# A change to a kernel

A Trainium2 kernel in raw Bass. Each change is traced through the code before it is run; then its result is given, and at the end why.

## The inputs

From the reference program:

~~~python
kernel_name = 'mk_seq_postln_d1_jaxref_r8_bbe017'
_drawn_inputs = setup_inputs
def setup_inputs(seed: int=0):
    np.random.seed(seed)
    _w = jnp.asarray
    def _L0_attn_setup():
        import jax, jax.numpy as jnp
        import numpy as np
        B, L, D_IN, D_OUT, H = (4, 256, 128, 128, 16)
        DH = D_OUT // H
        EPS = 1e-06
        def _rmsnorm(x, w):
            var = jnp.mean(jnp.square(x), axis=-1, keepdims=True)
            return x * jax.lax.rsqrt(var + EPS) * w
        key = jax.random.key(seed)
        ks = jax.random.split(key, 12)
        s_in = 1.0 / np.sqrt(D_IN)
        s_out = 1.0 / np.sqrt(D_OUT)
        return {'x': jax.random.normal(ks[0], (B, L, D_IN), jnp.float32), 'Wq': jax.random.normal(ks[1], (D_OUT, D_IN), jnp.float32) * s_in, 'Wk': jax.random.normal(ks[2], (D_OUT, D_IN), jnp.float32) * s_in, 'Wv': jax.random.normal(ks[3], (D_OUT, D_IN), jnp.float32) * s_in, 'Wg': jax.random.normal(ks[4], (D_OUT, D_IN), jnp.float32) * s_in, 'Wb': jax.random.normal(ks[5], (D_OUT, D_IN), jnp.float32) * s_in, 'Wa': jax.random.normal(ks[6], (H, D_IN), jnp.float32) * s_in, 'dt_bias': jnp.ones((H,), jnp.float32), 'A_log': jnp.log(jax.random.uniform(ks[7], (H,), jnp.float32, 0.001, 16.0)), 'norm_w': jnp.ones((DH,), jnp.float32), 'Wo': jax.random.normal(ks[8], (D_OUT, D_OUT), jnp.float32) * s_out, 'bo': jnp.zeros((D_OUT,), jnp.float32)}
    _L0_attn_in = _L0_attn_setup()
    def _L0_ffn_setup():
        import jax, jax.numpy as jnp
        import numpy as np
        S, B, H, I, E = (64, 2, 128, 352, 8)
        key = jax.random.key(seed)
        ks = jax.random.split(key, 5)
        return {'hidden_states': jax.random.normal(ks[0], (S, B, H), dtype=jnp.float32), 'router_w': jax.random.normal(ks[1], (E, H), dtype=jnp.float32) * 0.02, 'gate_w': jax.random.normal(ks[2], (E, I, H), dtype=jnp.float32) * 0.02, 'up_w': jax.random.normal(ks[3], (E, I, H), dtype=jnp.float32) * 0.02, 'down_w': jax.random.normal(ks[4], (E, H, I), dtype=jnp.float32) * 0.02}
    _L0_ffn_in = _L0_ffn_setup()
    _d = {'L0_attn_x': _L0_attn_in['x'], 'L0_attn_Wq': _L0_attn_in['Wq'], 'L0_attn_Wk': _L0_attn_in['Wk'], 'L0_attn_Wv': _L0_attn_in['Wv'], 'L0_attn_Wg': _L0_attn_in['Wg'], 'L0_attn_Wb': _L0_attn_in['Wb'], 'L0_attn_Wa': _L0_attn_in['Wa'], 'L0_attn_dt_bias': _L0_attn_in['dt_bias'], 'L0_attn_A_log': _L0_attn_in['A_log'], 'L0_attn_norm_w': _L0_attn_in['norm_w'], 'L0_attn_Wo': _L0_attn_in['Wo'], 'L0_attn_bo': _L0_attn_in['bo'], 'L0_ffn_router_w': _L0_ffn_in['router_w'], 'L0_ffn_gate_w': _L0_ffn_in['gate_w'], 'L0_ffn_up_w': _L0_ffn_in['up_w'], 'L0_ffn_down_w': _L0_ffn_in['down_w']}
    _x0 = _d['L0_attn_x']
    _d['L0_attn_x'] = jax.random.normal(jax.random.fold_in(jax.random.key(seed), 1), (16, 512, 128), dtype=_x0.dtype)
    del _x0
    return _d
def setup_inputs(seed=0):
    import zlib
    import numpy as np
    out = dict(_drawn_inputs(seed))
    spreads = {'L0_attn_dt_bias': (1.0, 0.6), 'L0_attn_norm_w': (1.0, 0.2), 'L0_attn_bo': (0.0, 0.1)}
    factors = {'L0_ffn_router_w': 6.232,
     'L0_ffn_gate_w': 5.903,
     'L0_ffn_up_w': 5.862,
     'L0_ffn_down_w': 5.863}
    for name, (base, spread) in spreads.items():
        noise = np.random.default_rng([zlib.crc32(name.encode()), seed]).standard_normal(out[name].shape)
        drawn = base * np.exp(spread * noise) if base else spread * noise
        out[name] = jnp.asarray(drawn.astype(out[name].dtype))
    for name, factor in factors.items():
        out[name] = (out[name] * factor).astype(out[name].dtype)
    return out
~~~

## The kernel

This version passes the check below. Parts that the changes do not touch are left out, as marked.

~~~python
from contextlib import ExitStack
import concourse.bass as bass
from concourse import mybir
F32 = mybir.dt.float32
I32 = mybir.dt.int32
ALU = mybir.AluOpType
ACT = mybir.ActivationFunctionType
AX = mybir.AxisListType.X
P = 128
NB, L, D = 16, 512, 128
H, DH = 16, 8
T, C = 32, 4
NW, NCH = L // T, T // C
WN = NB * T
NN = NB * NCH
TW = WN // P
NT = NW * TW
E, I = 8, 352
# ... lines 19 to 30 left out
def block_kernel(nc, t):
    ctx = ExitStack()
    with ctx:
# ... lines 34 to 97 left out
        decays = two_a("decays", [P, 2, 9, NCH])
# ... lines 99 to 104 left out
        upd = sa("upd", [P, DH * 2 * DH, C + 1])
        x_res = sa("x_res", [P, WN])
        gate = [sa(f"gate{n}", [P, WN]) for n in range(5)]
        q_gam = two_a("q_gam", [P, NCH, DH, 2, C])
        q_norm = [sa(f"q_norm{n}", [P, 2 * T]) for n in range(3)]
        qkd = two_a("qkd", [P, 160])
        s_keep = [sa(f"s_keep{n}", [P, DH, DH * 2]) for n in range(4)]
        d_keep = two_a("d_keep", [P, DH * 2, C, NCH])
# ... lines 113 to 123 left out
        chain_ps, y_ps, post_ps = pb[0:2], pb[2:4], pb[4]
        pre_ps = psum[:, 5:8, :]
        d_last = pre_ps[:, 0, :].rearrange("p (n j c) -> p n j c", j=C, c=NCH)
# ... lines 127 to 131 left out
        s_kld, s_qld, s_vld, s_bld, s_zld, s_yld = (sem(f"s_{n}ld") for n in "kqvbzy")
# ... lines 133 to 147 left out
        res2 += [sb(f"res2_{n}", [P, D + 1]) for n in range(TA, NV)]
        rows_out = [sb(f"rows_out{n}", [P, D]) for n in range(NO)]
        side = pre_ps[:, 2, :]
# ... lines 151 to 158 stand in the diff
        s_xs, s_scat = [sem(f"s_xs{n}") for n in range(NR)], [sem(f"s_scat{n}") for n in range(NO)]
        s_w = [sem(f"s_w{n}") for n in range(NG)]
        s_wpad, s_wmean, s_wdown = sem("s_wpad"), sem("s_wmean"), sem("s_wdown")
# ... lines 162 to 175 left out
        def count_of(r):
            bank = post_ps if r < NW - 4 else pre_ps[:, 1, :] if r == NW - 4 else side
            return bank[:, 0:(TW + 1) * E]
# ... lines 179 to 181 left out
        def table_a(eng, k):
# ... lines 183 to 187 left out
            over_s = lambda x: x.unsqueeze(1).to_broadcast([1, TA, E])
            steps = iota_t[:, 0:TA].unsqueeze(2).to_broadcast([1, TA, E])
# ... lines 190 to 201 left out
            if k == 4:
                ins = v.tensor_tensor_scan(ends, ones[0:1, 0:E], whole, 0.0, ALU.mult, ALU.add)
            if k == 5:
                ins = v.tensor_tensor(past, over_s(ends), steps, ALU.is_le)
            if k == 6:
                ins = v.tensor_reduce(expert_f[:, 0:TA], past, AX, ALU.add)
            if k == 7:
                ins = v.tensor_reduce(expert_ps, past, AX, ALU.add)
            if k == 8:
                ins = v.tensor_scalar(coef[:, :], whole, -float(P), float(REGION), ALU.mult, ALU.add)
            if k == 9:
                ins = v.tensor_tensor(past, past, over_s(coef[:, :]), ALU.mult)
            if k == 10:
                ins = v.tensor_reduce(row, past, AX, ALU.add)
            if k == 11:
                ins = v.scalar_tensor_tensor(row, iota_t[:, 0:TA], float(P), row, ALU.mult, ALU.add)
            if k == 12:
                ins = v.scalar_tensor_tensor(row_expert[0][:, 0:TA], row, float(E), expert_f[:, 0:TA], ALU.mult, ALU.add)
# ... lines 220 to 226 left out
        def table_b(eng, first, last):
# ... lines 228 to 231 left out
            over_s = lambda x: x.unsqueeze(1).to_broadcast([1, SB, E])
            for k in range(first, last):
# ... lines 234 to 239 left out
                if k == 2:
                    ins = v.scalar_tensor_tensor(tiles_i[:, :], counts, float(P - 1), region_at[0:1, :], ALU.add, ALU.subtract)
# ... lines 242 to 277 left out
        def after(eng, s, tile):
# ... lines 279 to 364 left out
        def expert_act(eng, step):
            A = nc.scalar.activation
            tile = step + 3
            if tile < NF:
                after(eng, s_xturn, tile)
                after(eng, s_up, tile - NX)
                A(xs_t[tile % NX][:, :], turn_ps(tile)[:, 0:P], ACT.Copy).then_inc(s_xt, 1)
# ... lines 372 to 383 left out
        last = mid[-1]
# ... lines 385 to 414 left out
        def finish_act(eng):
            def norm(tile):
# ... lines 417 to 423 left out
                nc.scalar.activation(rows_out[tile % NO][:, :], res2[tile % NV][:, 0:D], ACT.Copy,
                                     scale=rstd2[:, tile:tile + 1]).then_inc(s_norm, 1)
# ... lines 426 to 485 left out
        def centre_down(eng):
# ... lines 487 to 489 left out
            v.tensor_reduce(down_mean, w_down, AX, ALU.add).then_inc(s_wmean, 1)
# ... lines 491 to 506 left out
        s_prod, s_read, s_mix, s_delta, s_upd, s_state = (
            sem(f"s_{n}") for n in ("k_prod", "k_sum", "mix", "delta", "upd", "state"))
# ... lines 509 to 518 left out
            def step(self, label, win, ins):
                if self.dry:
                    self.steps.at[label, win] = len(self.steps.at) + 1
                else:
                    ins().then_inc(self.steps.sem, 1)
            def wait(self, steps, label, win):
                if not self.dry and (label, win) in steps.at:
                    self.eng.wait_ge(steps.sem, steps.at[label, win])
# ... lines 527 to 529 left out
            def wait_chunks(self, s, n):
                if not self.dry and n > 0:
                    self.eng.wait_ge(s, n)
        def pe_body(b):
# ... lines 534 to 555 left out
            def start_up():
# ... lines 557 to 586 left out
                b.wait(act, "k_ln", 0)
# ... lines 588 to 616 left out
            def residual(win):
                bank = post_of(win)
# ... lines 619 to 631 left out
                if win == NW - 2:
                    b.wait(act, "kq_s", NW - 1)
                    b.wait(dve, "before", NW - 4)
# ... lines 635 to 639 left out
            def attention(win):
                bank = post_of(win)
# ... lines 642 to 692 left out
            if b.last:
# ... lines 694 to 697 left out
                b.wait(pool, "y_prod2", p)
# ... lines 699 to 717 left out
            if b.tail:
                b.wait(dve, "y_next", p)
                late_chunks("y1_7", 7, 8)
                b.wait(dve, "y_prod2", p)
# ... lines 722 to 741 left out
                b.wait(dve, "before", NW - 3)
# ... lines 743 to 748 left out
                b.wait(dve, "before", NW - 2)
# ... lines 750 to 752 left out
            if b.load:
                b.wait_dma(s_xct[a % 2], a // 2 + 1)
                b.wait(act, "k_ln", a - 1)
# ... lines 756 to 764 left out
            if b.load and b.chain and w:
# ... lines 766 to 772 left out
            if b.post:
                b.wait(pool, "q_prod7", p)
                y_chunks(p, 1)
                b.wait(pool, "y_prod2", p)
                y_deltas()
            if b.load:
# ... lines 779 to 788 left out
            if b.route:
                count(w - 3)
            if b.pre:
# ... lines 792 to 796 left out
            if b.load:
# ... lines 798 to 805 left out
            if b.chain:
# ... lines 807 to 811 left out
                turn(o)
                router(o)
# ... lines 814 to 831 stand in the diff
                    return
                b.wait_chunks(s_read, 2 * (pair - 1))
                b.wait_dma(s_vld, win + 1)
                at = 2 * (pair % 2)
                b.step(f"fill{m}", win, lambda: A(prod[:, at:at + 2, :, DH],
                                                  v_h[win % 3][:, :, 2 * m:2 * m + 2].rearrange("p n c -> p c n"), ACT.Copy))
# ... lines 838 to 842 left out
            def y_root():
# ... lines 844 to 846 left out
                b.step("y_r0", p, lambda: A(y_rms[:, :], sums, ACT.Ln, scale=1.0 / DH))
                b.wait(act, "y_r0", p)
                b.step("y_r1", p, lambda: A(y_rms[:, :], y_rms[:, :], ACT.Exp, scale=-0.5))
            def softplus(win):
# ... lines 851 to 856 left out
                b.step("z_exp", win, lambda: A(z_log[:, :], z_log[:, :], ACT.Exp, scale=-1.0))
                b.wait(act, "z_exp", win)
                b.step("z_ln", win, lambda: A(z_log[:, :], z_log[:, :], ACT.Ln, bias=1.0))
            def decay_of(win):
                al = a_h[win % 2][:, :, :, :]
                b.wait(pool, "z_sum", win)
# ... lines 863 to 869 stand in the diff
                b.wait_dma(s_qld, win + 1)
                b.wait(pe, "kkqk", win - 1 if win > 1 else None)
                b.step("q_sq", win, lambda: A(kkqk[:, :, 192:256] if win else y_sq[:, :, :],
                                              q_h[win % 2][:, :, :, :, :].rearrange("p d b j c -> p d (b j c)"), ACT.Square))
            def q_ends(win):
                b.wait(pool, "q_prod7", win - 2)
                b.step("q_raw", win, lambda: A(q_gam[win % 2][:, 1:NCH, :, :, 0].rearrange("p c d b -> p d b c"),
                                               q_h[win % 2][:, :, :, C - 1, 0:NCH - 1], ACT.Copy))
                to = q_gam[(win + 1) % 2][:, 0, :, :, 0] if win < NW - 1 else q_end[:, :, :]
                b.wait(pool, "q_prod0", win - 1)
                b.step("q_next", win, lambda: A(to, q_h[win % 2][:, :, :, C - 1, NCH - 1], ACT.Copy))
            def solve_ends(win):
# ... lines 882 to 884 left out
                b.step("solve0", win, lambda: A(diag, b_h[win % 2][:, :, :, :], ACT.Copy, scale=-1.0))
# ... lines 886 to 895 left out
            def log_root(win):
                b.step("ln_ln", win, lambda: A(rstd[:, :], var[:, :], ACT.Ln, bias=ln_eps[:, 0:1], scale=1.0 / D))
                b.wait(act, "ln_ln", win)
                b.step("ln_r", win, lambda: A(rstd[:, :], rstd[:, :], ACT.Exp, scale=-0.5))
            def x1(win):
# ... lines 901 to 905 left out
                for i in range(TW):
                    b.step(f"x1_{i}", win, lambda: A(x1_all[:, at + i, 0:D], post_of(win)[:, i * D:(i + 1) * D], ACT.Copy,
                                                     scale=rstd[:, i:i + 1]))
            def x1_turned(win):
                b.wait(pe, "turn", win)
                b.wait(pe, "router", win - 1)
                b.step("x1_ct", win, lambda: A(x1_ct[:, :, :], post_of(win).rearrange("p (i n) -> p i n", i=TW), ACT.Copy))
            def router_logits(win):
                at = win * TW
                b.wait(pe, "router", win)
                b.step("logits", win, lambda: A(logits[:, at:at + TW, :],
                                                post_of(win)[:, 0:TW * E].rearrange("p (i e) -> p i e", i=TW), ACT.Copy))
            def start_up():
# ... lines 919 to 921 left out
                b.step("z_s", 0, lambda: A(z_s[0:H, :], pb[7][0:H, :], ACT.Copy))
                b.wait(pe, "nk", 0)
                b.step("k_ln", 0, lambda: A(k_sq[:, :], chain_ps[1], ACT.Ln))
                b.wait(act, "k_ln", 0)
                b.step("k_r", 0, lambda: A(k_sq[:, :], k_sq[:, :], ACT.Exp, scale=-0.5))
                b.wait(pe, "q", 0)
                b.step("kq_s", 0, lambda: A(kq_s[:, 1, :], pb[6], ACT.Copy))
# ... lines 929 to 933 left out
                b.step("tanh", 0, lambda: A(beta[:, :], y_ps[0], ACT.Tanh, scale=0.5))
                b.wait(act, "tanh", 0)
                b.step("beta", 0, lambda: A(beta[:, :], beta[:, :], ACT.Copy, bias=0.5, scale=0.5))
# ... lines 937 to 942 left out
                b.step("tanh", 1, lambda: A(ctx_t[:, :], y_ps[0], ACT.Tanh, scale=0.5))
# ... lines 944 to 952 left out
                b.step("k_ln", 1, lambda: A(k_sq[:, :], chain_ps[1], ACT.Ln))
                b.wait(act, "k_ln", 1)
                b.step("k_r", 1, lambda: A(k_sq[:, :], k_sq[:, :], ACT.Exp, scale=-0.5))
                if not b.dry:
                    b.eng.wait_ge(s_neg_a, 2)
                decay_of(0)
# ... lines 959 to 961 left out
                b.step("kq_s", 1, lambda: A(kq_s[:, :, :], pre_ps[:, 0:2, :], ACT.Copy))
                b.wait(act, "tanh", 1)
                b.wait_dma(s_bst, 1)
                b.step("beta", 1, lambda: A(beta[:, :], ctx_t[:, :], ACT.Copy, bias=0.5, scale=0.5))
# ... lines 966 to 968 left out
                fill(0)
                softplus(1)
            if b.start:
# ... lines 972 to 1000 stand in the diff
                y_square()
                y_root()
# ... lines 1003 to 1007 left out
                b.step("ln_ln", p, lambda: A(rstd[:, :], var[:, :], ACT.Copy, bias=LN_EPS, scale=1.0 / D))
# ... lines 1009 to 1013 left out
                x1_turned(p)
                if not b.dry:
# ... lines 1016 to 1022 stand in the diff
                b.wait(pe, "g", a)
                b.wait(pool, "ctx", a - 5)
# ... lines 1025 to 1030 stand in the diff
                b.wait(act, "tanh", a)
                b.step("beta", a, lambda: A(beta[:, :], beta[:, :], ACT.Copy, bias=0.5, scale=0.5))
# ... lines 1033 to 1084 stand in the diff
        def pool_body(b):
            w, a, n, p, o = b.win, b.ahead, b.near, b.prv, b.old
            tt = nc.gpsimd.tensor_tensor
            def mul(label, win, out, x, y, op=ALU.mult):
                b.step(label, win, lambda: tt(out, x, y, op))
            def q_times_s(win, c):
                g = win * NCH + c
                b.wait(act, f"s_keep{c}", win)
                if c % 4 == 0:
                    b.wait(pe, f"y{c // 4}", win - 1)
# ... lines 1095 to 1100 stand in the diff
                s = s_keep[g % 4][:, :, :].rearrange("p d (e b) -> p d e b", b=2).unsqueeze(4).to_broadcast(shape)
                q = q_gam[win % 2][:, c, :, :, :].unsqueeze(2).to_broadcast(shape)
                at = c * C % (T // 2)
# ... lines 1104 to 1108 left out
            def decay_powers(win):
                al, dk = a_h[win % 2], decays[win % 2]
# ... lines 1111 to 1115 left out
                mul("gam3", win, dk[:, :, 3, :], dk[:, :, 6, :], dk[:, :, 1, :])
# ... lines 1117 to 1129 left out
            def y_lags():
                b.wait(act, f"d_keep{NCH - 1}", p)
# ... lines 1132 to 1134 left out
                for d in range(C - 1):
                    size = (C - 1 - d) * NCH
                    shape = [P, DH, 2, size]
                    mul(f"y_prod{d}", p, y_prod[:, at:at + DH * 2 * size].rearrange("p (e b n) -> p e b n", e=DH, b=2),
                        d_keep[p % 2][:, :, 0:C - 1 - d, :].rearrange("p (e b) j c -> p e b (j c)", b=2),
                        qkd[p % 2][:, from_q:from_q + 2 * size].rearrange("p (b n) -> p b n", b=2).unsqueeze(1)
                        .to_broadcast(shape))
# ... lines 1142 to 1149 left out
            def start_up():
                al, dk = a_h[0], decays[0]
                kh, qh = k_h[0], q_h[0]
                b.wait(act, "z_ln", 0)
                mul("z_sum", 0, z_relu[:, :], z_relu[:, :], z_log[:, :], ALU.add)
# ... lines 1155 to 1160 left out
                b.wait(pool, "gam3", 0)
                gam = dk[:, :, 0:4, :].unsqueeze(1).to_broadcast([P, DH, 2, C, NCH])
                end = dk[:, :, 5:9, :].unsqueeze(2).to_broadcast([P, 2, DH, C, NCH])
# ... lines 1164 to 1170 left out
                mul("q_gam", 0, q_gam[0][:, :, :, :, 1:C].rearrange("p c d b j -> p d b j c"), qh[:, :, :, 0:C - 1, :],
# ... lines 1172 to 1174 left out
                mul("z_sum", 1, z_relu[:, :], z_relu[:, :], z_log[:, :], ALU.add)
# ... lines 1176 to 1199 left out
            if b.tail:
# ... lines 1201 to 1205 left out
                mul("ln_r", p, rstd[:, :], rstd[:, :], minus_half[:, :].to_broadcast([P, TW]), ALU.pow)
# ... lines 1207 to 1213 left out
            al, dk = a_h[n % 2], decays[n % 2]
            kh, qh = k_h[n % 2], q_h[n % 2]
            if b.pre:
# ... lines 1217 to 1223 left out
                        kh[:, :, :, 0:C - d, :].rearrange("p d b j c -> p d b (j c)"))
                    at += 2 * size
            if b.chain:
# ... lines 1227 to 1233 stand in the diff
            if b.chain:
                q_times_s(w, 1)
                sort(0, 4)
            if b.out:
                context(o)
            if b.pre:
                gam = dk[:, :, 0:4, :].unsqueeze(1).to_broadcast([P, DH, 2, C, NCH])
                end = dk[:, :, 5:9, :].unsqueeze(2).to_broadcast([P, 2, DH, C, NCH])
                b.wait(act, "decay_ends", n)
# ... lines 1243 to 1249 stand in the diff
                    gam[:, :, :, 0:C - 1, :])
            if b.chain:
                q_times_s(w, 2)
                sort(1, 4)
                q_times_s(w, 3)
            if b.pre:
# ... lines 1256 to 1258 left out
                for d, u in ((1, u1), (2, u2), (3, u3)):
                    size = (C - d) * NCH
                    mul(f"u{d}", n, u[:, :, :, :].rearrange("p (e b) j c -> p e b (j c)", b=2),
                        bh[:, :, d:C, :].rearrange("p (e b) j c -> p e b (j c)", b=2),
                        kkd[:, at:at + 2 * size].rearrange("p (b n) -> p b n", b=2).unsqueeze(1)
                        .to_broadcast([P, DH, 2, size]))
                    at += 2 * size
            if b.chain:
                q_times_s(w, 4)
                sort(2, 4)
            if b.load:
                b.wait(act, "k_r", a)
                mul("k_n", a, kq_s[:, 0, :], kq_s[:, 0, :], k_sq[:, :])
            if b.pre:
# ... lines 1273 to 1284 left out
            if b.chain:
                q_times_s(w, 5)
                sort(3, 4)
            if b.pre:
# ... lines 1289 to 1294 left out
            if b.chain:
                q_times_s(w, 6)
            if b.load:
                b.wait(act, "z_ln", a)
                mul("z_sum", a, z_relu[:, :], z_relu[:, :], z_log[:, :], ALU.add)
        def dve_body(b):
            w, a, n, p, o = b.win, b.ahead, b.near, b.prv, b.old
            v = nc.vector
            ps, al, dk, qd = pre_ps[:, 2, :], a_h[n % 2], decays[n % 2], qkd[n % 2]
# ... lines 1304 to 1307 left out
            def y_n_part(i, parts=1):
                b.step(f"y_n{i + parts - 1}", p, lambda: v.tensor_tensor(
                    y_n[:, i:i + parts, :], y_ps[p % 2][:, i * 2 * T:(i + parts) * 2 * T].rearrange("p (e n) -> p e n", e=parts),
                    y_rms[:, :].unsqueeze(1).to_broadcast([P, parts, 2 * T]), ALU.mult))
# ... lines 1312 to 1316 left out
            def qkd_part(d, win=n):
                to, at = qkd[win % 2], (0, 48, 80)[d]
                al_w, dk_w = a_h[win % 2], decays[win % 2]
                if d == 0:
                    b.step("qkd0", win, lambda: v.tensor_copy(to[:, 0:48], ps[:, 96:144]))
                else:
                    over = al_w[:, :, 1:C - 1, :] if d == 1 else dk_w[:, :, 4:5, :]
                    b.step(f"qkd{d}", win, lambda: v.tensor_tensor(q_lag(to, at, d), q_lag(ps, 96 + at, d), over, ALU.mult))
# ... lines 1325 to 1328 left out
            def y_next_part():
                b.wait(pool, "q_prod0", w)
                b.wait(pe, "y", p)
                b.step("y_next", p, lambda: v.tensor_reduce(
                    y_ps[p % 2].rearrange("p (n t) -> p n t", t=T)[:, :, T - 1],
                    q_prod[0][:, :, :, 0].rearrange("p d n -> p n d"), AX, ALU.add))
            def route_part(r, k):
                cand_r, before_r, top_r, place_r = (cand, before, top, place_f) if r < NW - 3 else (
                    tail_cand, tail_before, tail_top, tail_place)
                over_t = lambda x: x.unsqueeze(2).to_broadcast([P, TW, E])
                over_e = lambda x: x.unsqueeze(1).to_broadcast([P, TW, E])
                part_logits = logits[:, r * TW:(r + 1) * TW, :]
                hot = one_hot[:, 0:TW, :]
                if k == 0:
                    b.wait(act, "logits", r)
                    b.step("top", r, lambda: v.tensor_reduce(top_r, part_logits, AX, ALU.max))
                if k == 1:
                    b.wait(dve, "top", r)
                    b.step("best", r, lambda: v.tensor_tensor(cand_r, part_logits, over_t(top_r), ALU.is_equal))
                if k == 2:
                    b.wait(dve, "best", r)
                    b.step("cand", r, lambda: v.scalar_tensor_tensor(cand_r, cand_r, -float(E),
                                                                     over_e(iota_e[:, :]), ALU.mult, ALU.add))
                if k == 3:
                    b.wait(dve, "cand", r)
                    b.step("first", r, lambda: v.tensor_reduce(low[:, :], cand_r, AX, ALU.min))
                if k == 4:
                    b.wait(dve, "first", r)
                    b.step("one_hot", r, lambda: v.tensor_tensor(hot, cand_r, over_t(low[:, :]), ALU.is_equal))
                if k == 5:
                    b.wait(pe, "count", r)
                    b.wait(dve, "ends", r - 1)
                    b.step("before", r, lambda: v.tensor_tensor(
                        before_r, count_of(r)[:, 0:TW * E].rearrange("p (t e) -> p t e", e=E),
                        over_e(end_of(r)[:, :]), ALU.add))
                if k == 6:
                    b.step("ends", r, lambda: v.tensor_tensor(end_of(r + 1)[:, :], count_of(r)[:, TW * E:(TW + 1) * E],
                                                              end_of(r)[:, :], ALU.add))
                if k == 7:
                    b.wait(dve, "before", r)
                    b.step("mine", r, lambda: v.tensor_tensor(before_r, before_r, hot, ALU.mult))
                if k == 8:
                    b.wait(dve, "mine", r)
                    b.step("place_f", r, lambda: v.tensor_reduce(place_r, before_r, AX, ALU.add))
                if k == 9:
                    b.wait(dve, "place_f", r)
                    b.step("place", r, lambda: v.tensor_copy(place[:, r * TW:(r + 1) * TW], place_r))
            def start_up():
# ... lines 1377 to 1400 left out
                b.wait(pool, "gam3", 0)
# ... lines 1402 to 1406 left out
                for d in range(1, C):
                    mul(f"kkd{d}", lag(kkd_ps, lag_at[d], d), lag(chain_ps[0][:, 256:352], lag_at[d], d),
                        (a_h[0][:, :, 1:4, :], decays[0][:, :, 4:7:2, :], decays[0][:, :, 5:6, :])[d - 1])
                b.wait_dma(s_bld, 1)
                for label, d, u in (("u1", 1, u1_ps), ("u1_s", 1, u1), ("u2", 2, u2_ps), ("u3", 3, u3_ps)):
                    size = (C - d) * NCH
                    b.wait(dve, f"kkd{d}", 0)
                    mul(label, u[:, :, :, :].rearrange("p (e b) j c -> p e b (j c)", b=2),
                        bh[:, :, d:C, :].rearrange("p (e b) j c -> p e b (j c)", b=2),
                        kkd_ps[:, lag_at[d]:lag_at[d] + 2 * size].rearrange("p (b n) -> p b n", b=2).unsqueeze(1)
                        .to_broadcast([P, DH, 2, size]))
# ... lines 1418 to 1439 left out
            def early(c):
                if b.post and c == (3 if b.last else 4):
                    b.wait_dma(s_yst, p)
                if b.pre and c == 4:
                    b.wait(pool, "gam3", n)
                    b.wait(pool if n > 1 else dve, "u3", n - 1)
                    b.wait(pool, "y_prod2", n - 2)
                    b.wait(pe, "ms", n - 3)
            def between(c, k):
# ... lines 1449 to 1451 left out
                    return
                if w == 0 and c == 2 and k < 3:
# ... lines 1454 to 1469 stand in the diff
                    if k == 0:
                        b.wait(pe, "kkqk", n)
# ... lines 1472 to 1478 left out
                if b.pre and c == 5 and k == 4:
                    q_norm_part()
                if b.pre and c == 6 and k < 3:
# ... lines 1482 to 1486 left out
            def last_between(c, k):
                r = w - 3
                if c == 0 and k < 3:
# ... lines 1490 to 1499 stand in the diff
                    if k == 3:
                        b.wait(act, "y_r1", p)
# ... lines 1502 to 1511 stand in the diff
                    table_a_part(4 + k)
                if c == 7 and k < 2:
# ... lines 1514 to 1517 left out
            def last_outputs():
                e = b.eng
                if not b.dry:
                    e.wait_ge(s_state, NN)
                b.wait(act, "q_next", NW - 1)
                ends = mix[:, :, :, :].rearrange("p n i j -> p n (i j)")[:, :, 0:DH]
                b.step("y_ends", p, lambda: v.tensor_tensor(
                    ends.rearrange("p (e b) d -> p e b d", b=2),
                    chain_ps[0][:, 0:P].rearrange("p (e b d) -> p e b d", e=DH, b=2),
                    q_end[:, :, :].rearrange("p d b -> p b d").unsqueeze(1).to_broadcast([P, DH, 2, DH]), ALU.mult))
                b.wait(dve, "y_ends", p)
                b.wait(pe, "y1_6", NW - 1)
                b.step("y_next", p, lambda: v.tensor_reduce(
                    y_ps[p % 2].rearrange("p (n t) -> p n t", t=T)[:, :, T - 1], ends, AX, ALU.add))
# ... lines 1532 to 1535 left out
                b.wait(act, f"d_keep{NCH - 1}", p)
                b.wait(pe, "y", p - 1)
                at, from_q = 0, 0
                for d in range(C - 1):
                    size = (C - 1 - d) * NCH
                    b.step(f"y_prod{d}", p, lambda: v.tensor_tensor(
                        y_prod[:, at:at + DH * 2 * size].rearrange("p (e b n) -> p e b n", e=DH, b=2),
                        d_last[:, :, 0:C - 1 - d, :].rearrange("p (e b) j c -> p e b (j c)", b=2),
                        qkd[p % 2][:, from_q:from_q + 2 * size].rearrange("p (b n) -> p b n", b=2).unsqueeze(1)
                        .to_broadcast([P, DH, 2, size]), ALU.mult))
# ... lines 1546 to 1552 left out
                b.step("y_n7", p, lambda: v.tensor_tensor(
                    y_n[:, :, :], y_ps[p % 2].rearrange("p (e n) -> p e n", e=DH),
                    y_rms[:, :].unsqueeze(1).to_broadcast([P, DH, 2 * T]), ALU.mult))
                for k in range(5):
                    route_part(NW - 3, k)
# ... lines 1558 to 1560 left out
                for k in range(5, 10):
                    route_part(NW - 3, k)
                for k in range(5):
                    route_part(NW - 2, k)
# ... lines 1565 to 1567 left out
                for k in range(5, 10):
                    route_part(NW - 2, k)
                if not b.dry:
                    expert_dve(e, 4)
                for k in range(5):
                    route_part(NW - 1, k)
                if not b.dry:
                    expert_dve(e, 5)
                for k in range(5, 10):
                    route_part(NW - 1, k)
# ... lines 1578 to 1588 stand in the diff
                        b.wait(pool, "k_gam", w)
                    if g:
                        e.wait_ge(s_state, g)
                    v.tensor_tensor(pr[:, :, 0:DH].rearrange("p (e b j) d -> p e b j d", e=DH, b=2),
                                    s_in.unsqueeze(3).to_broadcast(wide),
                                    k_gam[par][:, c, :, :, :].unsqueeze(1).to_broadcast(wide), ALU.mult).then_inc(s_prod, 1)
                    if c == 0:
                        b.wait(pool, "k_end", w)
                        b.wait(pool if w else dve, "solve3", w)
                        b.wait(act, "solve0", w)
                    if c % 2 == 0:
# ... lines 1600 to 1609 stand in the diff
                if live:
                    e.wait_ge(s_read, g + 1)
                    v.tensor_tensor(mix[:, :, :, :], solve[par][:, c, :, :, :],
                                    k_s.rearrange("p (n j) -> p n j", j=C).unsqueeze(2).to_broadcast([P, DH * 2, C, C]),
                                    ALU.mult).then_inc(s_mix, 1)
                between(c, 1)
                if live:
                    e.wait_ge(s_mix, g + 1)
                    v.tensor_reduce(delta, mix[:, :, :, :], AX, ALU.add).then_inc(s_delta, 1)
                between(c, 2)
                if live:
                    e.wait_ge(s_delta, g + 1)
                    v.tensor_tensor(upd[:, :, 0:C].rearrange("p (e b d) j -> p e b d j", e=DH, b=2),
                                    delta.rearrange("p (e b) j -> p e b j", b=2).unsqueeze(3)
                                    .to_broadcast([P, DH, 2, DH, C]),
                                    k_end[par][:, c, :, :, :].unsqueeze(1).to_broadcast([P, DH, 2, DH, C]),
# ... lines 1626 to 1637 stand in the diff
                return
            for c in range(NCH if not b.tail else 0):
                chunk(c)
            if b.tail:
                last_outputs()
        def sp_body(b):
# ... lines 1644 to 1693 left out
            def k_load(win):
                b.wait(pool, "q_gam", win - 2)
                b.wait_dma(s_kst, win + 1)
                e.dma_start(k_h[win % 2][:, :, :, :, :].rearrange("p d b j c -> p (d b j c)"), packed(k_dram[win % 2])).then_inc(s_kld, 16)
            if b.start:
# ... lines 1699 to 1722 left out
                if not b.dry:
                    e.wait_ge(s_setup, n_setup)
                    e.dma_start(t["x_sorted"][E * REGION:E * (REGION + P), :].rearrange("(m p) d -> p m d", p=P),
                                no_token[:, :].unsqueeze(1).to_broadcast([P, E, D + 1])).then_inc(s_pad, 16)
# ... lines 1727 to 1794 left out
        def load(e, s, *names):
            for name in names:
                e.dma_start(tiles[name], t["consts"][name]).then_inc(s, 16)
        def fold_weights(e):
# ... lines 1799 to 1804 left out
            nc.vector.tensor_reduce(mean_b[:, :], bias_o[:, :], AX, ALU.add).then_inc(s_fold, 1)
            e.wait_ge(s_fold, 2)
            nc.vector.tensor_reduce(mean_w[:, :], w_o[:, :], AX, ALU.add).then_inc(s_fold, 1)
# ... lines 1808 to 1818 left out
        def late_constants(e):
            load(e, s_const, "below", "w_r")
            e.dma_start(bias_o[:, :], t["bo"].rearrange("(o n) -> o n", o=1).to_broadcast([P, D])).then_inc(s_const, 16)
            e.dma_start(iota_t[:, :], t["iota_t"]).then_inc(s_iota, 16)
        @block.sync
        def _(eng):
            def setup(e):
# ... lines 1826 to 1828 left out
                for tile, src in ((dt_h, t["dt_bias"]), (neg_a, t["A_log"])):
                    e.dma_start(tile[:, :], src.rearrange("(h o) -> h o", o=1).unsqueeze(0)
                                .to_broadcast([NB // 2, H, 1])).then_inc(s_head, 16)
                load(e, s_const, "w_o", "iota_e", "none")
                e.dma_start(norm_w[:, :], t["norm_w"].rearrange("(d o) -> d o", o=1).unsqueeze(0)
                            .to_broadcast([H, DH, 1])).then_inc(s_const, 16)
# ... lines 1835 to 1857 left out
        def _(eng):
            def setup(e):
                nc.vector.memset(no_token[:, 0:D], 0.0).then_inc(s_zero, 1)
                nc.vector.memset(ctx_t[:, 0:2 * P], 0.0).then_inc(s_zero, 1)
                nc.vector.memset(chain_ps[0][:, 0:P], 0.0).then_inc(s_setup, 1)
                for n in range(2):
                    nc.vector.memset(decays[n][:, :, 8, :], 1.0).then_inc(s_setup, 1)
# ... lines 1865 to 1869 left out
                nc.vector.memset(q_gam[0][:, 0, :, :, 0], 0.0).then_inc(s_setup, 1)
# ... lines 1871 to 1915 left out
~~~

## The check

Each version is built for the chip and then run in the instruction-level simulator with its race detector on. The run must end, and the outputs must be finite and agree with the reference within bounds. A version can fail by a data race, a semaphore race, a deadlock, NaN or inf, wrong values, a read of memory that it has not written, or a refusal by the build. The simulator fills memory that was never written with NaN and refuses most reads of bytes that still belong to an earlier tile.

## Change 1, to the kernel above

~~~diff
--- before.py
+++ after.py
@@ -151,8 +151,8 @@
         tail_cand, tail_before = (side[:, n:n + TW * E].rearrange("p (t e) -> p t e", e=E) for n in (2 * P, 2 * P + TW * E))
         tail_top, tail_place = side[:, 3 * P:3 * P + TW], side[:, 3 * P + TW:3 * P + 2 * TW]
         down_mean = side[:, 3 * P + 2 * TW:3 * P + 2 * TW + IC * E]
-        cand, before = (chain_ps[n][:, 2 * P:2 * P + TW * E].rearrange("p (t e) -> p t e", e=E) for n in range(2))
-        top, place_f = (chain_ps[n][:, 3 * P:3 * P + TW] for n in range(2))
+        cand, before = (chain_ps[n][:, 2 * P:2 * P + TW * E].rearrange("p (t e) -> p t e", e=E) for n in (1, 0))
+        top, place_f = (chain_ps[n][:, 3 * P:3 * P + TW] for n in (1, 0))
         s_iota, s_wexp = sem("s_iota"), sem("s_wexp")
         s_table_a, s_table_b, s_fill, s_pad = sem("s_table_a"), sem("s_table_b"), sem("s_fill"), sem("s_pad")
         s_sorted_a, s_sorted = sem("s_sorted_a"), sem("s_sorted")
@@ -814,18 +814,32 @@
         def act_body(b):
             w, a, n, p, o = b.win, b.ahead, b.near, b.prv, b.old
             A = nc.scalar.activation
-            def keep(g):
-                if g < 0 or g >= NW * NCH:
+            def deltas(g):
+                win, c = g // NCH, g % NCH
+                to = d_keep[win % 2][:, :, 0:C - 1, c] if win < NW - 1 else d_last[:, :, 0:C - 1, c]
+                from_d = chain_ps[(g + 1) % 2][:, P:P + 64].rearrange("p (n j) -> p n j", j=C)[:, :, 0:C - 1]
+                b.wait(pool, "y_prod2", win - 2)
+                b.step(f"d_keep{c}", win, lambda: A(to, from_d, ACT.Copy))
+            def serve(g):
+                if g >= NW * NCH:
                     return
                 win, c = g // NCH, g % NCH
                 bank = chain_ps[g % 2]
-                b.wait_chunks(s_upd, 2 * g + 2)
+                b.wait_chunks(s_prod, g + 1)
+                if c == 0:
+                    b.wait(pool, "gam3", win)
+                def fade():
+                    for i in range(2):
+                        last = A(upd[:, :, C].rearrange("p (e b d) -> p e b d", e=DH, b=2)[:, :, i, :],
+                                 bank[:, 0:P].rearrange("p (e b d) -> p e b d", e=DH, b=2)[:, :, i, :],
+                                 ACT.Copy, scale=decays[win % 2][:, i, 3, c:c + 1])
+                    return last
+                b.step(f"fade{c}", win, fade)
                 b.wait(pool, f"q_prod{(g - 4) % NCH}", (g - 4) // NCH)
                 b.step(f"s_keep{c}", win, lambda: A(s_keep[g % 4][:, :, :].rearrange("p d n -> p n d"),
                                                     bank[:, 0:P].rearrange("p (n d) -> p n d", d=DH), ACT.Copy))
-                to = d_keep[win % 2][:, :, 0:C - 1, c] if win < NW - 1 else d_last[:, :, 0:C - 1, c]
-                b.wait(pool, "y_prod2", win - 2)
-                b.step(f"d_keep{c}", win, lambda: A(to, bank[:, P:P + 64].rearrange("p (n j) -> p n j", j=C)[:, :, 0:C - 1], ACT.Copy))
+                if g:
+                    deltas(g - 1)
             def fill(pair):
                 win, m = pair // 4, pair % 4
                 if win < 0 or win >= NW:
@@ -863,7 +877,7 @@
                 b.wait(dve, "qkd2", win - 2)
                 b.wait(pool, "gam3", win - 2)
                 b.step("alpha", win, lambda: A(al.rearrange("p b j c -> p (b j c)"), z_relu[:, :], ACT.Exp, scale=neg_a[:, 0:1]))
-                b.wait_chunks(s_upd, 2 * NCH * (win - 1))
+                b.wait_chunks(s_upd, NCH * (win - 1))
                 b.wait(act, "alpha", win)
                 b.step("decay_ends", win, lambda: A(decays[win % 2][:, :, 0:8:7, :], al[:, :, 0:4:3, :], ACT.Copy))
             def q_squares(win):
@@ -972,29 +986,30 @@
                 start_up()
                 return
             if b.last:
-                keep(NCH * w - 1)
+                serve(NCH * w)
                 variance(o)
                 log_root(o)
                 x1(o)
-                keep(NCH * w)
+                serve(NCH * w + 1)
                 fill(4 * w + 1)
-                keep(NCH * w + 1)
+                serve(NCH * w + 2)
                 y_square()
                 x1_turned(o)
-                keep(NCH * w + 2)
+                serve(NCH * w + 3)
                 fill(4 * w + 2)
                 router_logits(o)
                 y_root()
-                keep(NCH * w + 3)
-                keep(NCH * w + 4)
+                serve(NCH * w + 4)
+                serve(NCH * w + 5)
                 fill(4 * w + 3)
-                keep(NCH * w + 5)
+                serve(NCH * w + 6)
+                serve(NCH * w + 7)
                 variance(p)
                 log_root(p)
                 x1(p)
-                keep(NCH * w + 6)
+                b.wait(dve, "y_ends", w)
+                deltas(NCH * w + 7)
                 x1_turned(p)
-                keep(NCH * w + 7)
                 router_logits(p)
                 return
             if b.tail:
@@ -1016,7 +1031,10 @@
                     expert_act(b.eng, 3)
                 router_logits(p)
                 return
-            keep(NCH * w - 1)
+            if b.chain:
+                serve(NCH * w)
+            if b.pre:
+                decay_of(n)
             if b.load:
                 if not b.dry:
                     nc.scalar.preload_act_table_set("silu_and_others")
@@ -1025,6 +1043,10 @@
                 b.step("silu", a, lambda: A(gate[a % 5][:, :], pre_ps[:, 1, :], ACT.Silu))
                 b.wait_dma(s_bst, a)
                 b.step("tanh", a, lambda: A(beta[:, :], pre_ps[:, 0, :], ACT.Tanh, scale=0.5))
+            if b.chain:
+                serve(NCH * w + 1)
+                fill(4 * w + 1)
+            if b.load:
                 b.wait(pe, "z", a)
                 b.wait_dma(s_zst, a)
                 b.step("z_s", a, lambda: A(z_s[0:H, :], zv_ps(a)[0:H, :], ACT.Copy))
@@ -1033,52 +1055,51 @@
                 if not b.dry:
                     nc.scalar.preload_act_table_set("natural_log_exp_and_others")
             if b.pre:
-                decay_of(n)
                 q_squares(n)
-            keep(NCH * w)
             if b.chain:
-                fill(4 * w + 1)
+                serve(NCH * w + 2)
             if b.load:
                 b.wait(pe, "v", a)
                 b.wait_dma(s_vst, a)
                 b.step("v_s", a, lambda: A(v_s[:, :], zv_ps(a), ACT.Copy, scale=-1.0))
-            keep(NCH * w + 1)
-            if b.load:
                 b.wait(pool, "k_n", a - 1)
                 b.wait(pe, "q", a)
                 b.step("k_sq", a, lambda: A(k_sq[:, :], pre_ps[:, 0, :], ACT.Square))
                 b.wait_dma(s_kst, a)
                 b.wait_dma(s_qst, a)
                 b.step("kq_s", a, lambda: A(kq_s[:, :, :], pre_ps[:, 0:2, :], ACT.Copy))
-            keep(NCH * w + 2)
             if b.chain:
                 fill(4 * w + 2)
+                serve(NCH * w + 3)
             if b.post:
                 y_square()
-            keep(NCH * w + 3)
             if b.load:
                 b.wait(pe, "nk", a)
                 b.step("k_ln", a, lambda: A(k_sq[:, :], pre_ps[:, 0, :], ACT.Ln))
                 b.wait(act, "k_ln", a)
                 b.step("k_r", a, lambda: A(k_sq[:, :], k_sq[:, :], ACT.Exp, scale=-0.5))
+            if b.chain:
+                serve(NCH * w + 4)
             if b.post:
                 y_root()
-            keep(NCH * w + 4)
-            if b.chain:
-                fill(4 * w + 3)
             if b.pre:
                 q_ends(n)
                 solve_ends(n)
+            if b.chain:
+                serve(NCH * w + 5)
+                fill(4 * w + 3)
             if b.out:
                 variance(o)
                 log_root(o)
                 x1(o)
-            keep(NCH * w + 5)
+            if b.chain:
+                serve(NCH * w + 6)
             if b.out:
                 x1_turned(o)
             if b.load:
                 softplus(a)
-            keep(NCH * w + 6)
+            if b.chain:
+                serve(NCH * w + 7)
             fill(4 * w + 4)
             if b.out:
                 router_logits(o)
@@ -1095,6 +1116,7 @@
                 if c == 0:
                     b.wait(dve, "y_next", win - 2)
                     b.wait(act, "q_next", win - 1)
+                    b.wait(pool, "q_gam", win)
                 if c == 1:
                     b.wait(act, "q_raw", win)
                 shape = [P, DH, DH, 2, C]
@@ -1227,7 +1249,7 @@
                 q_times_s(w, 0)
             if b.pre:
                 b.wait(act, "alpha", n)
-                b.wait_chunks(s_upd, 2 * NCH * w)
+                b.wait(act, f"fade{NCH - 1}", w - 1)
                 decay_powers(n)
                 b.wait_dma(s_qld, n + 1)
                 query_key(n)
@@ -1243,7 +1265,7 @@
                 b.wait(pool, "gam3", n)
                 b.wait_chunks(s_prod, NCH * w)
                 mul("k_gam", n, k_gam[n % 2][:, :, :, :, :].rearrange("p c b j d -> p d b j c"), kh[:, :, :, :, :], gam)
-                b.wait_chunks(s_upd, 2 * NCH * w)
+                b.wait_chunks(s_upd, NCH * w)
                 mul("k_end", n, k_end[n % 2][:, :, :, :, :].rearrange("p c b d j -> p b d j c"),
                     kh[:, :, :, :, :].rearrange("p d b j c -> p b d j c"), end)
                 mul("q_gam", n, q_gam[n % 2][:, :, :, :, 1:C].rearrange("p c d b j -> p d b j c"), qh[:, :, :, 0:C - 1, :],
@@ -1454,16 +1476,12 @@
                     first_queries(k)
                 if b.route and c == 0 and k < 3:
                     route_part(r, k)
-                if b.route and c == 1 and k == 4:
-                    route_part(r, 3)
-                if b.route and c == 2 and k == 0:
-                    route_part(r, 4)
+                if b.route and c == 2 and k < 2:
+                    route_part(r, 3 + k)
                 if b.route and c == 3 and k < 3:
                     route_part(r, 5 + k)
-                if b.route and c == 6 and k == 4:
-                    route_part(r, 8)
-                if b.route and c == 7 and k == 0:
-                    route_part(r, 9)
+                if b.route and c == 7 and k < 2:
+                    route_part(r, 8 + k)
                 if b.post and c == 2 and k == 3:
                     y_next_part()
                 if b.pre and c == 4 and k < 3:
@@ -1490,10 +1508,8 @@
                     route_part(r, k)
                 if c == 1 and k == 3:
                     y_next_part()
-                if c == 1 and k == 4:
-                    route_part(r, 3)
-                if c == 2 and k == 0:
-                    route_part(r, 4)
+                if c == 2 and k < 2:
+                    route_part(r, 3 + k)
                 if c == 3 and k < 3:
                     route_part(r, 5 + k)
                 if c == 3 and 3 <= k:
@@ -1502,10 +1518,8 @@
                     y_n_part(k - 3)
                 if c == 4 and k < 3:
                     y_n_part(2 + 2 * k, 2)
-                if c == 4 and k == 4:
-                    route_part(r, 8)
-                if c == 5 and k == 0:
-                    route_part(r, 9)
+                if c == 5 and k < 2:
+                    route_part(r, 8 + k)
                 if c == 5 and 1 <= k:
                     table_a_part(k - 1)
                 if c == 6:
@@ -1578,11 +1592,11 @@
             def chunk(c):
                 live = b.chain and not b.dry
                 e, g, par = b.eng, w * NCH + c, w % 2
-                bank, after = chain_ps[g % 2], chain_ps[(g + 1) % 2]
+                bank, other = chain_ps[g % 2], chain_ps[(g + 1) % 2]
                 wide = [P, DH, 2, C, DH]
                 s_in = bank[:, 0:P].rearrange("p (e b d) -> p e b d", e=DH, b=2)
-                delta = bank[:, P:P + 64].rearrange("p (n j) -> p n j", j=C)
-                k_s = bank[:, P + 64:P + 128]
+                delta = other[:, P:P + 64].rearrange("p (n j) -> p n j", j=C)
+                k_s = other[:, P + 64:P + 128]
                 pr = prod[:, g % 4, :, :]
                 if live:
                     if c == 0:
@@ -1600,10 +1614,11 @@
                         b.wait(act, f"fill{c // 2}", w)
                 early(c)
                 if live:
-                    v.tensor_tensor(upd[:, :, C].rearrange("p (e b d) -> p e b d", e=DH, b=2), s_in,
-                                    decays[par][:, :, 3, c].unsqueeze(1).unsqueeze(3).to_broadcast([P, DH, 2, DH]),
-                                    ALU.mult).then_inc(s_upd, 1)
-                if live:
+                    if g:
+                        b.wait(act, f"s_keep{(g - 1) % NCH}", (g - 1) // NCH)
+                        b.wait(act, f"d_keep{(g - 2) % NCH}", (g - 2) // NCH)
+                    else:
+                        b.wait(act, "k_ln", 1)
                     e.wait_ge(s_prod, g + 1)
                     v.tensor_reduce(k_s, pr, AX, ALU.add).then_inc(s_read, 1)
                 between(c, 0)
@@ -1626,12 +1641,9 @@
                                     ALU.mult).then_inc(s_upd, 1)
                 between(c, 3)
                 if live:
-                    if g:
-                        b.wait(act, f"d_keep{(g - 1) % NCH}", (g - 1) // NCH)
-                    else:
-                        b.wait(act, "k_ln", 1)
-                    e.wait_ge(s_upd, 2 * g + 2)
-                    v.tensor_reduce(after[:, 0:P], upd[:, :, :], AX, ALU.add).then_inc(s_state, 1)
+                    b.wait(act, f"fade{c}", w)
+                    e.wait_ge(s_upd, g + 1)
+                    v.tensor_reduce(other[:, 0:P], upd[:, :, :], AX, ALU.add).then_inc(s_state, 1)
                 between(c, 4)
             if b.start:
                 start_up()
~~~

### Trace

**Step 1. Hunks in diff order.**
- `cand, before` and `top, place_f`: `chain_ps` banks swapped, so cand/top sit in bank 1 and before/place_f in bank 0.
- `keep` becomes `serve` plus `deltas`. ACT now does the decay of the state (`fade`, column C of `upd`), `s_keep`, and `d_keep` one chunk late.
- `decay_of`: s_upd target halved.
- ACT order rewritten for the last window and for normal windows, with `decay_of(n)` moved forward.
- Pool: wait on q_gam in `q_times_s`, wait on fade7 before `decay_powers`, s_upd halved before k_end.
- DVE: route parts 3, 4, 8, 9 move. k_s and delta go to `other`. The DVE decay is removed. Waits on s_keep, d_keep and fade are set.

**Step 2. s_upd counts.** Two increments per chunk become one, from the update multiply only. The targets are `NCH * (win - 1)`, `NCH * w` and `e.wait_ge(s_upd, g + 1)`. At g=0 the reduce needs 1; at g=127 it needs 128. All match one increment per chunk. The column-C half is covered by `b.wait(act, f"fade{c}", w)`.

**Step 3. Is `upd[:, :, C]` overwritten too early?** `serve(g)` waits for s_prod g+1. The multiply that raises it follows `e.wait_ge(s_state, g)`, so the reduce of chunk g-1 has finished reading `upd`. DVE writes columns 0:C concurrently, which are other bytes. g=0 has no earlier reader.

**Step 4. Is fade legal, and signalled in full?** The input `[:, :, i, :]` has shape [P, DH, DH] and the output slice has the same shape. The scale is `decays[..][:, i, 3, c:c + 1]`, a [P,1] SBUF operand. The Trainium skill's ScalarE page allows per-partition scale pointers. Only the second ACTIVATE increments. The PSUM page calls the ScalarE queue strict FIFO, and both instructions belong to that queue; this leans on completion in that order. `gam3` is awaited at c=0, before the first use of row 3 in each window.

**Step 5. Bank collision in the chain.** Take g=10 (w=1, c=2).
- The DVE multiply reads bank 0 and raises s_prod to 11. ACT then reads bank 0 three times: fade, s_keep, and `deltas(9)` from `chain_ps[(9+1)%2]`, also bank 0.
- DVE meanwhile writes k_s, delta and state in bank 1. Before k_s it waits for s_keep of g=9 and d_keep of g=8, which are ACT's last reads of bank 1 (state 9, delta 8).
- At g=11 the multiply reads bank 1 while ACT may still read bank 0. k_s then goes to bank 0 after s_keep of 10 and d_keep of 9.

The alternation is exact.

**Step 6. The ends of that chain.** At g=0, k_s goes to bank 1, which the start-up `k_ln` 1 read; `b.wait(act, "k_ln", 1)` now stands before k_s. At g=1 the key ("d_keep7", -1) is absent, and no delta was read. At g=127 state and delta both land in bank 0. DVE's `y_ends` reads bank 0, and ACT's `deltas(NCH * w + 7)` follows `b.wait(dve, "y_ends", w)`. That step is labelled `p` in the tail, which is NW-1, the same as w in the last window. The later printed tail routes keep off bank 0: they use `tail_cand` in `side`.

**Step 7. Route parts.** Parts 0 to 2 at c=0 and 3, 4 at c=2 touch cand/top in bank 1; c is even, so ACT owns bank 0. Parts 5 and 7 at c=3 and 8, 9 at c=7 (c=5 in the last window) touch bank 0 while ACT owns bank 1. All lie in k<3, after the k_s waits. The chain only writes columns 0:256, so cand and before survive between chunks. `first_queries` at c=2, w=0 has its body left out, so its banks cannot be read; the printed `qkd_part` with its `win` argument reads `pre_ps[:, 2]`.

**Step 8. Delta and decay buffers reused?** `deltas` waits for y_prod2 of win-2 before overwriting `d_keep[win % 2]`. Pool overwrites decays row 3 for n after fade7 of w-1, the last ACT reader of that parity. Fade7 itself followed s_prod 8w, so earlier DVE readers (qkd, kkd) are ordered too. At k_gam/k_end, `s_prod` 8w and `s_upd` 8w cover the DVE readers of window w-1.

**Step 9. Does early `decay_of(n)` block?** It waits for z_sum n, which Pool issues at the end of window w-1 after `z_ln`. Pool's wait there on s_keep6 is served by ACT in w-1. Exp runs before the silu preload, so natural_log_exp from the previous window is still the requested set.

**Step 10. Deadlock between ACT and DVE, normal window.** Of DVE, serve(8w+c) needs only the multiply of chunk c, which needs fade of c-1.
- fill(4w+1) follows serve 1; chunk 2 needs it after its multiply. fill(4w+2) needs s_read 8w+2, whose reduce needs only serve(8w). fill(4w+3) needs s_read 8w+4 and stands after serve 5; chunk 6 needs it.
- y_next at chunk 2, k=3 waits for PE y p. It sits before the multiply of chunk 3, while v_s, k_sq and kq_s stand after serve 2 and before serve 3, so PE can be released first.
- one_hot at c=2, k=1 needs serve 1 and fill 1, already done before z_s.
- y_square follows serve 3; the y_next it may need is at chunk 2.
- y_root follows serve 4. `early` places the s_yst wait at c=4, so y_n is not expected before it; the exact line is left out.
- serve 4 to 7 wait for q_prod0 to q_prod3 of w, which Pool issues before u1 needs kkd from chunk 4. serve(8w+8) waits for q_prod4 w, issued in window w.

No cycle appears.

**Step 11. Last window.** Chunk 3, k=3 waits for y_r1 p; y_root stands after serve 3 and before serve 4. y_square after serve 2 has y_next from chunk 1. residual(14) waits for `before` 12, at chunk 3. ACT's wait for y_ends needs s_state 128, which needs fade7, issued in serve 7 before it. DVE's y_prod in the tail waits for d_keep7, issued after y_ends, which precedes it on DVE. This runs through.

**Step 12. q_times_s.** The wait on q_gam names a Pool step of the previous window, already issued, so it can only add order. s_keep slot g%4 is still guarded by q_prod of g-4.

**Step 13. Weighing.** No fault was found. The values are the same product and sum with the decay moved to ACT. The riskiest new access is DVE's k_s write into `other` beside ACT's reads; it is closed by the pair of waits on s_keep g-1 and d_keep g-2. Residual risk lies in the unseen PE and route lines and in the single increment for two fades. The forecast is a pass.

Verdict before the run: it passes the check (chance of passing: 83 in 100).

### Result

The version passed the check. It also gave the right result on a Trainium2 chip.

## Why change 1 passed

A near version failed with a data race:

~~~text
RaceCondition: Single-core race (core 0)
READ(q_gam0) without proper synchronization with prior op WRITE(q_gam0) which is Pool instruction #16, but this READ is only synchronized with Pool instructions through #14.
Prior Instruction I-10688 :  PL TensorTensor wait:S[s_qld]>=16 out=[dt.float32@q_gam0_set+1:[[512, 128], [4, 16], [1, 3], [64, 8]]] in=[dt.float32@q_h0_set:[[512, 128], [32, 16], [1, 24]], dt.float32@decays0_set:[[144, 128], [0, 8], [72, 2], [1, 24]]] op=AluOpType.mult  update:S[s_pool]++1
[cut]
~~~

From that version to this one:

~~~diff
--- before.py
+++ after.py
@@ -1117,4 +1117,5 @@
                     b.wait(dve, "y_next", win - 2)
                     b.wait(act, "q_next", win - 1)
+                    b.wait(pool, "q_gam", win)
                 if c == 1:
                     b.wait(act, "q_raw", win)
~~~

The place that could most easily have broken is the first `q_times_s(w, 0)`. It reads `q_gam[win % 2]`, which an earlier Pool step wrote. The rule comes from the message: Pool issue order does not count as synchronization, so the read needs a wait that reaches the writer.

In the earlier kernel `keep(g)` waited for `2 * g + 2` on `s_upd`. For g=0 that value came only after DVE had passed `b.wait(pool, "k_end", w)`. The printed window code issues `k_end` before `q_gam`, so that wait alone need not reach the q_gam write. The order is more plainly supplied by ACT's own queue: `decay_of(n)` stood before `keep(NCH * w)`, and its `b.wait(pool, "z_sum", win)` names a Pool step that `start_up` issues after `q_gam` 0 (taking n as w + 1).

Now `serve(0)` stands before `decay_of(n)`, so the `z_sum` wait no longer precedes `s_keep0`. It waits for `s_prod` 1, whose multiply follows `b.wait(pool, "k_gam", w)`, and for `gam3`. `s_keep0` therefore carries less Pool history.

The near run shows this: the read of q_gam0 was synchronized through Pool #14, while the writer was #16, with `s_qld` at 16 and decays0 as input. That matches the `q_gam` step of window 0. The added `b.wait(pool, "q_gam", win)` closes the gap.

Both operands appear to start at partition 0, so each Q7 core reads partitions it wrote itself. The GPSIMD page states stale reads for partitions that a different core wrote. Harm to a chip from the near version is unclear and not run.

The bank alternation is kept by the DVE waits on `s_keep` and `d_keep`.

The trace in hindsight. Step 5 decided the PSUM side: `s_keep` of g-1 and `d_keep` of g-2 are the last ACT reads of the bank that DVE writes next. Step 12 reached the protecting line but missed its role. It called q_gam "a Pool step of the previous window"; for window 0 it is in `start_up`. It then dismissed the wait as one that "can only add order", without asking which order the new ACT sequence had stopped supplying. Step 9 looked at the `z_sum` wait of `decay_of(n)` only for blocking, and did not note that `serve(NCH * w)` now runs ahead of it. The near run shows it is needed. The other recounted numbers stand, among them `s_read` 8w+2 and 8w+4. Steps 7, 10 and 11 leaned on left-out PE, route and `y_n` lines; the pass settles those doubts for the simulator, and the chip gave the right result.

To carry over. When a change makes a wait fire on an earlier event, or moves an instruction ahead of a wait in its queue, list every write the old wait had also ordered, including writes by the reader's own Pool queue, and find a wait that still reaches each.
